# Parallel transformer block: causal ALiBi attention plus a sign-weight linear layer

A Trainium2 kernel in Tile, and a series of changes to it. Each change is traced through the code, then its result is given.

The kernel projects `x` to keys, queries and values, runs causal ALiBi attention per group of four heads, and adds a linear layer whose weights are signs scaled by `alpha`. Projection and linear work live in Python generators: each unit of `fill` advances `pieces["now"]` to its next yield and then every generator in `sides` once, in list order. The attention loop emits `first_scores`, `sums`, the `shifts` chains, `weigh_values` and `second_scores`, with two calls of `fill` in each trip. Under `tc.manual_schedule()` each engine takes its instructions in the order in which the code emits them, and Tile adds the semaphores and hands out slots at first writes. PSUM is split into `ps_s` with five buffers, `ps_f` with two for products and transposes, and `ps_o` with one.

## The kernel

This version passes the check below.

~~~python
from contextlib import ExitStack
import concourse.bass as bass
import concourse.tile as tile
from concourse import mybir
from concourse.masks import make_identity
from concourse._compat import with_exitstack
FP = mybir.dt.float32
FR = mybir.dt.float32r
BF = mybir.dt.bfloat16
AF = mybir.ActivationFunctionType
ALU = mybir.AluOpType
AX = mybir.AxisListType
N_HEADS = 32
HEAD_DIM = 32
CLIP_QKV = 8.0
ALIBI_BIAS_MAX = 8.0
EPS = 1e-5
MASKED = -3.0e38
LOWEST = -3.4e38
@with_exitstack
def parallel_block_kernel(
    ctx: ExitStack,
    tc: tile.TileContext,
    x: bass.AP,
    wqkv_t: bass.AP,
    q_w: bass.AP,
    q_b: bass.AP,
    k_w: bass.AP,
    k_b: bass.AP,
    wout_t: bass.AP,
    wffn_t: bass.AP,
    bias: bass.AP,
    out: bass.AP,
):
    nc = tc.nc
    B, S, D = x.shape
    P = 128
    NT = S // P
    NC = D // P
    HALF = 512
    NH2 = D // HALF
    G = 4
    NQB = S // HALF
    NQ = HALF // P
    LEAD = 3
    RING = 18
    RATE_1, RATE_2 = 1.08, 0.75
    QK_SCALE = HEAD_DIM ** (-0.5)
    slopes = [2.0 ** (-(h + 1) * ALIBI_BIAS_MAX / N_HEADS) for h in range(N_HEADS)]
    ctx.enter_context(tc.manual_schedule())
    const = ctx.enter_context(tc.tile_pool(name="const", bufs=1))
    big = ctx.enter_context(tc.tile_pool(name="big", bufs=1))
    wpool = ctx.enter_context(tc.tile_pool(name="w", bufs=RING))
    group = ctx.enter_context(tc.tile_pool(name="group", bufs=3))
    work = ctx.enter_context(tc.tile_pool(name="work", bufs=2))
    small = ctx.enter_context(tc.tile_pool(name="small", bufs=4))
    dram = ctx.enter_context(tc.tile_pool(name="dram", bufs=2, space=bass.MemoryType.DRAM))
    ps_s = ctx.enter_context(tc.tile_pool(name="ps_s", bufs=5, space=bass.MemoryType.PSUM))
    ps_f = ctx.enter_context(tc.tile_pool(name="ps_f", bufs=2, space=bass.MemoryType.PSUM))
    ps_o = ctx.enter_context(tc.tile_pool(name="ps_o", bufs=1, space=bass.MemoryType.PSUM))
    nc.scalar.preload_act_table_set("natural_log_exp_and_others")
    ident = const.tile([P, P], FP, tag="ident", name="ident")
    make_identity(nc, ident)
    ident_b = const.tile([P, P], BF, tag="ident_b", name="ident_b")
    nc.vector.tensor_copy(ident_b, ident)
    ones_b = const.tile([P, P], BF, tag="ones_b", name="ones_b")
    nc.vector.memset(ones_b, 1.0)
    mean_w = const.tile([P, P], FP, tag="mean_w", name="mean_w")
    nc.vector.memset(mean_w, 1.0 / D)
    eps_t = const.tile([P, 1], FP, tag="eps", name="eps_t")
    nc.vector.memset(eps_t, EPS)
    NO = NT
    rel = const.tile([P, S], FP, tag="rel", name="rel")
    behind = const.tile([P, P], FP, tag="behind", name="behind")
    pos = const.tile([P, G, NT], FP, tag="pos", name="pos")
    off = const.tile([P, NO], FP, tag="off", name="off")
    kpos = const.tile([P, N_HEADS, NO], FP, tag="kpos", name="kpos")
    steep = const.tile([P, N_HEADS, 1], FP, tag="steep", name="steep")
    inv_q = const.tile([P, NC], FP, tag="inv_q", name="inv_q")
    lnp = const.tile([P, 4, NC], FP, tag="lnp", name="lnp")
    lnq = const.tile([P, 2, NC], FP, tag="lnq", name="lnq")
    alpha = const.tile([P, D], FP, tag="alpha", name="alpha")
    shift_b = const.tile([P, NT, P], BF, tag="shift", name="shift_b")
    bias_bc = const.tile([P, D], FP, tag="bias_bc", name="bias_bc")
    def constants():
        nc.gpsimd.iota(
            rel,
            pattern=[[1, S]],
            base=-(S - P),
            channel_multiplier=-1,
            allow_small_or_imprecise_dtypes=True,
        )
        nc.gpsimd.affine_select(
            out=rel,
            in_=rel,
            compare_op=ALU.is_ge,
            fill=MASKED,
            base=S - P,
            pattern=[[-1, S]],
            channel_multiplier=1,
        )
        nc.vector.memset(behind, 0.0)
        nc.gpsimd.affine_select(
            out=behind,
            in_=behind,
            compare_op=ALU.is_ge,
            fill=MASKED,
            base=0,
            pattern=[[1, P]],
            channel_multiplier=-1,
        )
        nc.gpsimd.iota(
            pos,
            pattern=[[0, G * NQB], [P, NT // NQB]],
            base=-(HALF // 2),
            channel_multiplier=1,
            allow_small_or_imprecise_dtypes=True,
        )
        nc.gpsimd.iota(
            off,
            pattern=[[P, NO]],
            base=-(NT - NT // NQB) * P - HALF // 2,
            channel_multiplier=1,
            allow_small_or_imprecise_dtypes=True,
        )
        for h in range(N_HEADS):
            nc.gpsimd.tensor_scalar(kpos[:, h, :], off, slopes[h], None, ALU.mult)
            nc.vector.memset(steep[:, h, :], 1.0 / slopes[h])
            r0 = HEAD_DIM * (h % G)
            nc.vector.memset(
                inv_q[r0 : r0 + HEAD_DIM, h // G : h // G + 1], QK_SCALE / slopes[h]
            )
        for j, src in enumerate((q_w, q_b, k_w, k_b)):
            nc.sync.dma_start(lnp[:, j, :], src)
        for j in range(2):
            nc.vector.tensor_tensor(lnq[:, j, :], lnp[:, j, :], inv_q, ALU.mult)
        nc.gpsimd.memset(shift_b, 0.0)
        nc.gpsimd.dma_start(bias_bc, bias.partition_broadcast(P))
    stream = []
    for b in range(B):
        for what, e0 in (("k", D), ("q", 0), ("v", 2 * D)):
            stream.append((f"{what}{b}", wqkv_t, e0))
    stream.append(("f", wffn_t, 0))
    stream.append(("o", wout_t, 0))
    W = {}
    to_load = [
        (what, src, e0, n, c)
        for what, src, e0 in stream
        for n in range(NH2)
        for c in range(NC)
    ]
    def load_weights(count):
        for _ in range(min(count, len(to_load))):
            what, src, e0, n, c = to_load.pop(0)
            w = wpool.tile([P, HALF], FP, tag="w", name=f"w_{what}_{n}_{c}")
            nc.sync.dma_start(
                w, src[c * P : (c + 1) * P, e0 + n * HALF : e0 + (n + 1) * HALF]
            )
            W[what, n, c] = w
    done = set()
    sides = []
    def advance_sides():
        for s in list(sides):
            if next(s, None) is None:
                sides.remove(s)
    def io_tile(name):
        return work.tile([P, D], FP, tag="io", name=name, bufs=5)
    def raw_tile(name):
        return work.tile([P, D], FP, tag="raw", name=name, bufs=3)
    def fill_tile(name):
        return ps_f.tile([P, HALF], FP, tag="f", name=name)
    def tokens(t):
        return slice(t * P, (t + 1) * P)
    def half(n):
        return slice(n * HALF, (n + 1) * HALF)
    kd, qd, vd, od, xd, part = ({} for _ in range(6))
    for b in range(B):
        for what, d in (("k", kd), ("q", qd), ("o", od), ("x", xd)):
            d[b] = dram.tile([NC, P, S], FP, tag=f"{what}d", name=f"{what}d_{b}")
        vd[b] = dram.tile([S, D], FP, tag="vd", name=f"vd_{b}")
        part[b] = dram.tile([S, D], FP, tag="part", name=f"part_{b}")
    def products(ps, lhs, what, n, last):
        for c in range(NC):
            nc.tensor.matmul(
                ps, lhs[:, c, :], W[what, n, c], start=(c == 0), stop=(c == NC - 1)
            )
            if last:
                load_weights(1)
            if c % 2 == 1 and c < NC - 1:
                yield True
    def stats_of(src, what):
        stats = small.tile([P, NH2, 6], FP, tag="stats", name=f"stats_{what}")
        for n in range(NH2):
            nc.vector.bn_stats(stats[:, n, :], src[:, half(n)])
        return stats
    def spread(stats, what):
        mv = small.tile([P, 2], FP, tag="mv", name=f"mv_{what}")
        nc.vector.bn_aggr(mv, stats.rearrange("p n s -> p (n s)"))
        rstd = small.tile([P, 1], FP, tag="rstd", name=f"rstd_{what}")
        nc.scalar.activation(rstd, mv[:, 1:2], AF.Ln, bias=eps_t)
        nc.scalar.activation(rstd, rstd, AF.Exp, scale=-0.5)
        t = small.tile([P, 1], FP, tag="newton", name=f"newton_{what}")
        nc.gpsimd.tensor_tensor(t, rstd, rstd, ALU.mult)
        nc.gpsimd.tensor_scalar(mv[:, 1:2], mv[:, 1:2], EPS, -0.5, ALU.add, ALU.mult)
        nc.gpsimd.tensor_tensor(t, t, mv[:, 1:2], ALU.mult)
        nc.gpsimd.tensor_scalar(t, t, 1.5, None, ALU.add)
        nc.gpsimd.tensor_tensor(rstd, rstd, t, ALU.mult)
        return mv, rstd
    def transposed(src, c0, what):
        ps = ps_f.tile([P, 4, P], FP, tag="f", name=f"tr_{what}_{c0}")
        for j in range(4):
            nc.tensor.transpose(
                ps[:, j, :], src[:, (c0 + j) * P : (c0 + j + 1) * P], ident
            )
        return ps
    xT = {}
    xin = {}
    def load_x(b, t):
        xin[b, t] = io_tile(f"x_{b}_{t}")
        nc.sync.dma_start(xin[b, t], x[b, tokens(t), :])
    def layernorm(b, t):
        what = f"x{b}_{t}"
        if t == 0:
            xT[b] = big.tile([P, NC, S], FP, tag="big", name=f"xT_{b}")
        src = xin.pop((b, t))
        stats = stats_of(src, what)
        mv, rstd = spread(stats, what)
        yield True
        xn = raw_tile(f"xn_{b}_{t}")
        nc.vector.tensor_scalar(
            xn, src, mv[:, 0:1], rstd, ALU.subtract, ALU.mult
        )
        yield True
        for c0 in range(0, NC, 4):
            ps = transposed(xn, c0, what)
            dst = xT[b][:, c0 : c0 + 4, tokens(t)]
            if c0 == 0:
                nc.scalar.copy(dst, ps)
            else:
                nc.vector.tensor_copy(dst, ps)
            if c0 == 0:
                yield True
        nc.gpsimd.dma_start(
            xd[b][:, :, tokens(t)].rearrange("c p s -> p c s"), xT[b][:, :, tokens(t)]
        )
    def clip(dst, ps):
        nc.vector.tensor_scalar(dst, ps, -CLIP_QKV, CLIP_QKV, ALU.max, ALU.min)
    def to_channels(what, b, t, raw, par, at, d):
        name = f"{what}{b}_{t}"
        stats = stats_of(raw, name)
        mv, rstd = spread(stats, name)
        yield True
        yield True
        nc.vector.tensor_scalar(raw, raw, mv[:, 0:1], rstd, ALU.subtract, ALU.mult)
        yield True
        dst = work.tile([P, NC, P], FP, tag="io", name=f"{what}T_{b}_{t}", bufs=5)
        for c0 in range(0, NC, 4):
            tr = transposed(raw, c0, name)
            for c in range(c0, c0 + 4):
                sc, bi = par[:, at, c : c + 1], par[:, at + 1, c : c + 1]
                if c0 == 0:
                    nc.scalar.activation(
                        dst[:, c, :], tr[:, c - c0, :], AF.Identity, bias=bi, scale=sc
                    )
                else:
                    nc.vector.tensor_scalar(
                        dst[:, c, :], tr[:, c - c0, :], sc, bi, ALU.mult, ALU.add
                    )
            if c0 == 0:
                yield True
        nc.gpsimd.dma_start(d[b][:, :, tokens(t)].rearrange("c p s -> p c s"), dst)
        if t == NT - 1:
            done.add((what, b))
    def keys_or_queries(what, b):
        par, at, d = (lnp, 2, kd) if what == "k" else (lnq, 0, qd)
        if what == "k":
            load_x(b, 0)
            if b == 0:
                load_weights(RING)
            load_x(b, 1)
            for _ in layernorm(b, 0):
                yield True
        for t in range(NT):
            if what == "k" and t + 1 < NT:
                sides.append(layernorm(b, t + 1))
                if t + 2 < NT:
                    load_x(b, t + 2)
            raw = raw_tile(f"{what}raw_{b}_{t}")
            lhs = xT[b][:, :, tokens(t)]
            for n in range(NH2):
                ps = fill_tile(f"mm_{what}{b}_{t}_{n}")
                yield from products(ps, lhs, f"{what}{b}", n, t == NT - 1)
                clip(raw[:, half(n)], ps)
                yield True
            sides.append(to_channels(what, b, t, raw, par, at, d))
    def values(b):
        for t in range(NT):
            dst = io_tile(f"v_{b}_{t}")
            for n in range(NH2):
                ps = fill_tile(f"mm_v{b}_{t}_{n}")
                yield from products(
                    ps, xT[b][:, :, tokens(t)], f"v{b}", n, t == NT - 1
                )
                clip(dst[:, half(n)], ps)
                yield True
            nc.gpsimd.dma_start(vd[b][tokens(t), :], dst)
        done.add(("v", b))
    def binary_linear():
        sg = big.tile([P, NC, D], FR, tag="big", name="sg")
        for n in range(NH2):
            ps = fill_tile(f"ps_a_{n}")
            for c in range(NC):
                w = W["f", n, c]
                aw = raw_tile(f"absw_{n}_{c}")
                nc.vector.scalar_tensor_tensor(
                    aw[:, :HALF], w, -1.0, w, ALU.mult, ALU.max
                )
                nc.scalar.activation(sg[:, c, half(n)], w, AF.Sign)
                load_weights(1)
                nc.tensor.matmul(
                    ps, mean_w, aw[:, :HALF], start=(c == 0), stop=(c == NC - 1)
                )
                yield True
            nc.vector.tensor_copy(alpha[:, half(n)], ps)
        every = [(b, t) for b in range(B) for t in range(NT)]
        ready = {}
        def prepare(b, t):
            xt = work.tile([P, NC, P], FP, tag="io", name=f"xt_{b}_{t}", bufs=5)
            nc.sync.dma_start(xt, xd[b][:, :, tokens(t)].rearrange("c p s -> p c s"))
            xr = io_tile(f"xr_{b}_{t}")
            nc.sync.dma_start(xr, x[b, tokens(t), :])
            yield True
            nc.gpsimd.tensor_tensor(xr, xr, bias_bc, ALU.add)
            hl = []
            for c0 in range(0, NC, 4):
                two = work.tile(
                    [P, 2, 4, P], FR, tag="hl", name=f"hl_{b}_{t}_{c0}", bufs=3
                )
                high, low = two[:, 0, :, :], two[:, 1, :, :]
                whole = xt[:, c0 : c0 + 4, :]
                nc.vector.tensor_copy(high, whole)
                nc.vector.tensor_tensor(low, whole, high.bitcast(FP), ALU.subtract)
                hl.append(two)
                ready[b, t] = xr, hl
                yield True
        for _ in prepare(*every[0]):
            pass
        for a, (b, t) in enumerate(every):
            xr, hl = ready.pop((b, t))
            if a + 1 < len(every):
                sides.append(prepare(*every[a + 1]))
            fo = raw_tile(f"fo_{b}_{t}")
            for n in range(NH2):
                ps = fill_tile(f"mm_f{b}_{t}_{n}")
                for m in range(2 * NC):
                    c = m // 2
                    nc.tensor.matmul(
                        ps,
                        hl[c // 4][:, m % 2, c % 4, :],
                        sg[:, c, half(n)],
                        start=(m == 0),
                        stop=(m == 2 * NC - 1),
                    )
                    if m == 7:
                        yield True
                nc.vector.tensor_tensor(
                    fo[:, half(n)], ps, alpha[:, half(n)], ALU.mult
                )
                yield True
            nc.gpsimd.tensor_tensor(xr, xr, fo, ALU.add)
            nc.gpsimd.dma_start(part[b][tokens(t), :], xr)
    def output(b):
        ot, xr = {}, {}
        def load(t):
            ot[t] = work.tile([P, NC, P], FP, tag="io", name=f"ot_{b}_{t}", bufs=5)
            nc.sync.dma_start(ot[t], od[b][:, :, tokens(t)].rearrange("c p s -> p c s"))
            xr[t] = io_tile(f"po_{b}_{t}")
            nc.sync.dma_start(xr[t], part[b][tokens(t), :])
        load(0)
        for t in range(NT):
            if t + 1 < NT:
                load(t + 1)
            for n in range(NH2):
                ps = fill_tile(f"mm_o{b}_{t}_{n}")
                yield from products(ps, ot[t], "o", n, False)
                dst = xr[t][:, half(n)]
                nc.vector.tensor_tensor(dst, dst, ps, ALU.add)
                yield True
            nc.gpsimd.dma_start(out[b, tokens(t), :], xr[t])
    def before_attention():
        for b in range(B):
            yield from keys_or_queries("k", b)
            yield from keys_or_queries("q", b)
            yield from values(b)
        done.add("projected")
        yield from binary_linear()
        done.add("binary")
    pieces = {"now": before_attention(), "due": 0.0}
    def fill(count):
        pieces["due"] += count
        while pieces["due"] >= 1.0:
            pieces["due"] -= 1.0
            if pieces["now"] is not None and next(pieces["now"], None) is None:
                pieces["now"] = None
            advance_sides()
    def fill_until(what):
        while what not in done:
            fill(1)
    st = {}
    def load_keys(b, g):
        for what, d in (("k", kd), ("q", qd)):
            tile_ = group.tile([P, S], FP, tag=what, name=f"{what}g_{b}_{g}")
            nc.sync.dma_start(tile_, d[b][g])
            st[what, b, g] = tile_
    def load_values(b, g):
        v = group.tile([P, NT, P], FP, tag="v", name=f"vg_{b}_{g}", bufs=2)
        nc.sync.dma_start(
            v, vd[b].rearrange("(t p) d -> p t d", p=P)[:, :, g * P : (g + 1) * P]
        )
        st["v", b, g] = v
    def open_group(b, g):
        for what in ("mx", "nm", "den"):
            st[what, b, g] = small.tile(
                [P, G, NT], FP, tag=what, name=f"{what}_{b}_{g}", bufs=2
            )
    def first_scores(b, g, i, k0):
        L = (i + 1) * P
        n = min(HALF, L - k0)
        q, k = st["q", b, g], st["k", b, g]
        for j in range(G):
            r = slice(32 * j, 32 * j + 32)
            ps = ps_s.tile([P, HALF], FP, tag="s", name=f"s1_{b}_{g}_{i}_{k0}_{j}")
            nc.tensor.matmul(
                ps[:, :n], q[r, tokens(i)], k[r, k0 : k0 + n], start=True, stop=True
            )
            st["s1", j] = ps
        for j in range(G):
            ps = st.pop(("s1", j))
            if k0 == 0:
                st["pr", b, g, i, j] = work.tile(
                    [P, S], FP, tag="pr", name=f"pr_{b}_{g}_{i}_{j}", bufs=5
                )
            pr = st["pr", b, g, i, j]
            o0 = S - L + k0
            m = st["mx", b, g][:, j, i : i + 1]
            nc.vector.tensor_tensor_reduce(
                out=pr[:, k0 : k0 + n],
                in0=ps[:, :n],
                in1=rel[:, o0 : o0 + n],
                scale=slopes[g * G + j],
                scalar=LOWEST if k0 == 0 else m,
                op0=ALU.add,
                op1=ALU.max,
                accum_out=m,
            )
        if k0 + n < L:
            return None
        nm = st["nm", b, g]
        nc.vector.tensor_scalar(nm[:, :, i], st["mx", b, g][:, :, i], -1.0, None, ALU.mult)
        def sums():
            for j in range(G):
                pr = st.pop(("pr", b, g, i, j))
                nc.scalar.activation(
                    pr[:, :L],
                    pr[:, :L],
                    AF.Exp,
                    bias=nm[:, j, i : i + 1],
                    accum_out=st["den", b, g][:, j, i : i + 1],
                )
        return sums
    def shifts(b, g):
        nm, den = st.pop(("nm", b, g)), st.pop(("den", b, g))
        st.pop(("mx", b, g))
        nc.scalar.activation(den, den, AF.Ln)
        yield True
        sh = small.tile([P, G, NT], FP, tag="sh", name=f"sh_{b}_{g}", bufs=2)
        nc.vector.tensor_tensor(sh, nm, den, ALU.subtract)
        nc.vector.tensor_tensor(sh, sh, steep[:, g * G : (g + 1) * G, :].to_broadcast([P, G, NT]), ALU.mult)
        nc.vector.tensor_tensor(sh, sh, pos, ALU.subtract)
        sb = shift_b.rearrange("p i (j r) -> p j i r", j=G)
        for n in range(3):
            nc.vector.tensor_copy(sb[:, :, :, n], sh)
            if n < 2:
                nc.vector.tensor_tensor(sh, sh, sb[:, :, :, n], ALU.subtract)
        yield True
        ps = ps_f.tile([P, NT, P], BF, tag="f", name=f"trs_{b}_{g}")
        for i in range(NT):
            nc.tensor.transpose(ps[:, i, :], shift_b[:, i, :], ident_b)
        rows = small.tile([P, S], BF, tag="rows", name=f"rows_{b}_{g}", bufs=2)
        nc.vector.tensor_copy(rows, ps.rearrange("p i q -> p (i q)"))
        st["rows", b, g] = rows
    def second_scores(b, g, qb, kt):
        q0 = max(kt * P, qb * HALF)
        n = (qb + 1) * HALF - q0
        q, k, rows = st["q", b, g], st["k", b, g], st["rows", b, g]
        banks = [
            ps_s.tile([P, HALF], FP, tag="s", name=f"s2_{b}_{g}_{qb}_{kt}_{j}")
            for j in range(G)
        ]
        for j in range(G):
            r = slice(32 * j, 32 * j + 32)
            nc.tensor.matmul(
                banks[j][:, :n], k[r, tokens(kt)], q[r, q0 : q0 + n], start=True, stop=False
            )
        for j in range(G):
            r = slice(32 * j, 32 * j + 3)
            nc.tensor.matmul(
                banks[j][:, :n], ones_b[r, :], rows[r, q0 : q0 + n], start=False, stop=True
            )
        a = kt - qb * NQ + NT - NQ
        for j in range(G):
            if q0 == kt * P:
                nc.vector.tensor_tensor(banks[j][:, :P], banks[j][:, :P], behind, ALU.add)
        for j in range(G):
            h = g * G + j
            pT = work.tile(
                [P, HALF], FP, tag="pT", name=f"pT_{b}_{g}_{qb}_{kt}_{j}", bufs=8
            )
            nc.scalar.activation(
                pT[:, :n],
                banks[j][:, :n],
                AF.Exp,
                bias=kpos[:, h, a : a + 1],
                scale=slopes[h],
            )
            st["pT", j] = pT
    def weigh_values(b, g, qb, kt):
        q0 = max(kt * P, qb * HALF)
        n = (qb + 1) * HALF - q0
        last = (qb + 1) * NQ - 1
        if kt == 0:
            st["o"] = ps_o.tile([P, HALF], FP, tag="o", name=f"o_{b}_{g}_{qb}")
        po = st["o"]
        v = st["v", b, g]
        for j in range(G):
            nc.tensor.matmul(
                po[32 * j : 32 * j + 32, HALF - n :],
                v[:, kt, 32 * j : 32 * j + 32],
                st.pop(("pT", j))[:, :n],
                start=(kt == 0),
                stop=(kt == last),
            )
        if kt == last:
            ot = work.tile([P, HALF], FP, tag="ot", name=f"o_{b}_{g}_{qb}")
            nc.vector.tensor_copy(ot, st.pop("o"))
            nc.gpsimd.dma_start(od[b][g][:, half(qb)], ot)
            if (g, qb) == (NC - 1, NQB - 1):
                done.add(("o", b))
    first, second = [], []
    groups = [(b, g) for b in range(B) for g in range(NC)]
    for b, g in groups:
        for i in range(NT):
            for k0 in range(0, (i + 1) * P, HALF):
                first.append((b, g, i, k0))
        for qb in range(NQB):
            for kt in range((qb + 1) * NQ):
                second.append((b, g, qb, kt))
    per = len(first) // len(groups)
    lead = per + LEAD
    steps = len(first) + lead + 1
    fill(6)
    constants()
    fill_until(("q", 0))
    load_keys(0, 0)
    fill(20)
    sums, chains = None, []
    turn = B * per * NC // B + lead
    for n in range(steps):
        u, m = n // per, n - lead
        if n % per == per - 4 and u + 1 < len(groups):
            if groups[u + 1][1] == 0:
                fill_until(("q", groups[u + 1][0]))
            load_keys(*groups[u + 1])
        if n % per == 1 and 0 < u <= len(groups):
            fill_until(("v", groups[u - 1][0]))
            load_values(*groups[u - 1])
        if n == turn + 2:
            rest = pieces["now"]
            def after(rest=rest):
                if rest is not None:
                    yield from rest
                yield from output(0)
                done.add("output")
            pieces["now"] = after()
        rate = RATE_1 if n < turn else RATE_2
        if n < len(first):
            if n % per == 0:
                open_group(*groups[u])
            held = first_scores(*first[n])
            if sums is not None:
                sums()
            sums = held
        elif sums is not None:
            sums()
            sums = None
        for c in list(chains):
            if next(c, None) is None:
                chains.remove(c)
        if n % per == 0 and 0 < u <= len(groups):
            chains.append(shifts(*groups[u - 1]))
            next(chains[-1])
        fill(rate)
        if 0 <= m - 1 < len(second):
            weigh_values(*second[m - 1])
        if 0 <= m < len(second):
            second_scores(*second[m])
        fill(rate)
    fill_until("output")
    for _ in output(1):
        advance_sides()
_OUT = ((2, 1024, 1024), "float32")
def kernel(**inputs):
    import numpy as _np
    import concourse.bacc as _bacc
    import concourse.tile as _tile
    from concourse import mybir as _mybir
    from concourse.bass_utils import run_bass_kernel_spmd as _run
    def given(name):
        return _np.asarray(inputs[name])
    def columns(name):
        return _np.ascontiguousarray(given(name).reshape(-1, 128).T)
    def transposed(name):
        return _np.ascontiguousarray(given(name).T)
    laid = {
        "x": _np.ascontiguousarray(given("L0_attn_hidden_states")),
        "wqkv_t": transposed("L0_attn_Wqkv"),
        "q_w": columns("L0_attn_q_ln_w"),
        "q_b": columns("L0_attn_q_ln_b"),
        "k_w": columns("L0_attn_k_ln_w"),
        "k_b": columns("L0_attn_k_ln_b"),
        "wout_t": transposed("L0_attn_Wout"),
        "wffn_t": transposed("L0_ffn_weight_real"),
        "bias": _np.ascontiguousarray(given("L0_ffn_bias")),
    }
    nc = _bacc.Bacc("TRN2", target_bir_lowering=False, num_devices=1)
    arrays, args = {}, []
    for name, a in laid.items():
        arrays[f"in_{name}_dram"] = a
        args.append(
            nc.dram_tensor(
                f"in_{name}_dram", a.shape, _mybir.dt.from_np(a.dtype), kind="ExternalInput"
            ).ap()
        )
    shape, dtype = _OUT
    args.append(
        nc.dram_tensor(
            "out_dram", shape, _mybir.dt.from_np(_np.dtype(dtype)), kind="ExternalOutput"
        ).ap()
    )
    with _tile.TileContext(nc) as tc:
        parallel_block_kernel(tc, *args)
    r = _run(nc, [arrays], core_ids=[0])
    return r.results[0]["out_dram"]
~~~

## The check

Each version is built for the chip and then run in the instruction-level simulator with its race detector on. The run must end, and the outputs must be finite and agree with the reference within bounds. A version can fail by a data race (a PSUM bank conflict among them), a semaphore race, a deadlock, NaN or inf, wrong values, a read of memory that it has not written, or a refusal by the build. The simulator fills memory that was never written with NaN and refuses most reads of bytes that still belong to an earlier tile. Tile gives a tile its slot at its first write; tiles of one tag take their slots in the order in which the code first writes them, while other ready work may be reordered; a deadlock over slots is found when the kernel is built.

## Change 1, to the kernel above

~~~diff
--- before.py
+++ after.py
@@ -366,7 +366,6 @@
                 nc.vector.tensor_tensor(
                     fo[:, half(n)], ps, alpha[:, half(n)], ALU.mult
                 )
-                yield True
             nc.gpsimd.tensor_tensor(xr, xr, fo, ALU.add)
             nc.gpsimd.dma_start(part[b][tokens(t), :], xr)
     def output(b):
@@ -385,7 +384,6 @@
                 yield from products(ps, ot[t], "o", n, False)
                 dst = xr[t][:, half(n)]
                 nc.vector.tensor_tensor(dst, dst, ps, ALU.add)
-                yield True
             nc.gpsimd.dma_start(out[b, tokens(t), :], xr[t])
     def before_attention():
         for b in range(B):
~~~

The change drops the `yield True` after the `alpha` multiply in `binary_linear` and the one after the residual add in `output`, so each token tile spans fewer fill steps. Two things are to be checked: whether `prepare` has set `ready` and appended each `hl` half before `ready.pop` and the matmuls use them, and whether the tiles of `ps_f` that are open together fit its two buffers.

`prepare` loads in its first step, writes the first `hl` tile and sets `ready[b, t] = xr, hl` in its second, and writes the other tile in its third. A token now takes two steps: `m` 0–7 of half 0; then `m` 8–15, the multiply and `m` 0–7 of half 1. The rest of half 1 falls in the next token's step one. The next token's `prepare` is appended in step one, so `ready` is set in step two, ahead of `ready.pop`. Its second tile joins the same list in the new token's step one, and `hl[1]` is indexed in step two. That tile takes the slot of the old token's first tile, whose last reader is already emitted, so three buffers hold.

In `ps_f` the multiply stands before half 1's tile, and the add in `output` before the next product tile. At every yield at most one product tile is open. `transposed` and `shifts` are each followed by the readers of their tile in the same step, so each wait for a slot is on an instruction earlier in the code.

Verdict: it passes the check.

Result: the version passed the check.

## Change 2, on top of change 1

~~~diff
--- before.py
+++ after.py
@@ -233,13 +233,12 @@
         yield True
         for c0 in range(0, NC, 4):
             ps = transposed(xn, c0, what)
+            yield True
             dst = xT[b][:, c0 : c0 + 4, tokens(t)]
             if c0 == 0:
                 nc.scalar.copy(dst, ps)
             else:
                 nc.vector.tensor_copy(dst, ps)
-            if c0 == 0:
-                yield True
         nc.gpsimd.dma_start(
             xd[b][:, :, tokens(t)].rearrange("c p s -> p c s"), xT[b][:, :, tokens(t)]
         )
@@ -366,6 +365,7 @@
                 nc.vector.tensor_tensor(
                     fo[:, half(n)], ps, alpha[:, half(n)], ALU.mult
                 )
+                yield True
             nc.gpsimd.tensor_tensor(xr, xr, fo, ALU.add)
             nc.gpsimd.dma_start(part[b][tokens(t), :], xr)
     def output(b):
@@ -384,6 +384,7 @@
                 yield from products(ps, ot[t], "o", n, False)
                 dst = xr[t][:, half(n)]
                 nc.vector.tensor_tensor(dst, dst, ps, ALU.add)
+                yield True
             nc.gpsimd.dma_start(out[b, tokens(t), :], xr[t])
     def before_attention():
         for b in range(B):
~~~

The change puts a yield between each transpose and its copy in `layernorm`, in place of the single yield after the first copy, and restores the yields in `binary_linear` and `output`. Two things are to be checked: whether `ps_f`'s two buffers suffice when `layernorm`'s tile is held beside a product tile and `to_channels`' transposes, and whether `xT` is written before the next token's products read it.

Take token tile 1 of the first batch's keys, eight steps long. After each step `to_channels` of tile 0 advances, then `layernorm` of tile 2. Step 3 transposes `layernorm`'s first group. In step 4 half 0 is clipped, `to_channels` transposes and reads its first group, and `layernorm` copies its first group and transposes its second, whose copy now lies behind a yield. Step 5 opens half 1's product tile with `c` 0 and 1. Both `ps_f` buffers are taken: an unfinished product and `layernorm`'s second tile.

`to_channels` then asks for its second tile. The product needs `c` 2–7, which follow these transposes on the tensor engine. `layernorm`'s tile needs `nc.vector.tensor_copy(dst, ps)`, which follows on the vector engine the four `tensor_scalar` that read the missing tile. Two slots, each held by work queued behind the request, so nothing moves.

`xT` itself is in order: a tile's `layernorm` is emitted in full before that tile's products.

Verdict: it deadlocks.

Result: the version deadlocked.

~~~text
DeadlockException: Deadlock detected!
Tile tr_k0_0_4_428 (needed by I-429, InstMatmult from kernel.py::212) is waiting for a slot of tag 'f' of pool 'ps_f' (bufs=2); all of that tag's slots are held by mm_k0_1_1_425, tr_x0_2_4_420.
If the tiles on a line above must be live at the same time, raise bufs= for their tag or give some of them another tag.
  line 649, in kernel: with _tile.TileContext(nc) as tc:
~~~

## Change 3, on top of change 1

~~~diff
--- before.py
+++ after.py
@@ -58,7 +58,6 @@
     ps_s = ctx.enter_context(tc.tile_pool(name="ps_s", bufs=5, space=bass.MemoryType.PSUM))
     ps_f = ctx.enter_context(tc.tile_pool(name="ps_f", bufs=2, space=bass.MemoryType.PSUM))
     ps_o = ctx.enter_context(tc.tile_pool(name="ps_o", bufs=1, space=bass.MemoryType.PSUM))
-    nc.scalar.preload_act_table_set("natural_log_exp_and_others")
     ident = const.tile([P, P], FP, tag="ident", name="ident")
     make_identity(nc, ident)
     ident_b = const.tile([P, P], BF, tag="ident_b", name="ident_b")
@@ -75,12 +74,14 @@
     pos = const.tile([P, G, NT], FP, tag="pos", name="pos")
     off = const.tile([P, NO], FP, tag="off", name="off")
     kpos = const.tile([P, N_HEADS, NO], FP, tag="kpos", name="kpos")
-    steep = const.tile([P, N_HEADS, 1], FP, tag="steep", name="steep")
+    steep = const.tile([P, N_HEADS, NT], FP, tag="steep", name="steep")
     inv_q = const.tile([P, NC], FP, tag="inv_q", name="inv_q")
     lnp = const.tile([P, 4, NC], FP, tag="lnp", name="lnp")
     lnq = const.tile([P, 2, NC], FP, tag="lnq", name="lnq")
     alpha = const.tile([P, D], FP, tag="alpha", name="alpha")
-    shift_b = const.tile([P, NT, P], BF, tag="shift", name="shift_b")
+    shift_b = [
+        const.tile([P, NT, P], BF, tag=f"shift{n}", name=f"shift_b{n}") for n in range(2)
+    ]
     bias_bc = const.tile([P, D], FP, tag="bias_bc", name="bias_bc")
     def constants():
         nc.gpsimd.iota(
@@ -134,7 +135,8 @@
             nc.sync.dma_start(lnp[:, j, :], src)
         for j in range(2):
             nc.vector.tensor_tensor(lnq[:, j, :], lnp[:, j, :], inv_q, ALU.mult)
-        nc.gpsimd.memset(shift_b, 0.0)
+        for n in range(2):
+            nc.gpsimd.memset(shift_b[n], 0.0)
         nc.gpsimd.dma_start(bias_bc, bias.partition_broadcast(P))
     stream = []
     for b in range(B):
@@ -186,7 +188,7 @@
             )
             if last:
                 load_weights(1)
-            if c % 2 == 1 and c < NC - 1:
+            if c % 2 == 1:
                 yield True
     def stats_of(src, what):
         stats = small.tile([P, NH2, 6], FP, tag="stats", name=f"stats_{what}")
@@ -199,12 +201,6 @@
         rstd = small.tile([P, 1], FP, tag="rstd", name=f"rstd_{what}")
         nc.scalar.activation(rstd, mv[:, 1:2], AF.Ln, bias=eps_t)
         nc.scalar.activation(rstd, rstd, AF.Exp, scale=-0.5)
-        t = small.tile([P, 1], FP, tag="newton", name=f"newton_{what}")
-        nc.gpsimd.tensor_tensor(t, rstd, rstd, ALU.mult)
-        nc.gpsimd.tensor_scalar(mv[:, 1:2], mv[:, 1:2], EPS, -0.5, ALU.add, ALU.mult)
-        nc.gpsimd.tensor_tensor(t, t, mv[:, 1:2], ALU.mult)
-        nc.gpsimd.tensor_scalar(t, t, 1.5, None, ALU.add)
-        nc.gpsimd.tensor_tensor(rstd, rstd, t, ALU.mult)
         return mv, rstd
     def transposed(src, c0, what):
         ps = ps_f.tile([P, 4, P], FP, tag="f", name=f"tr_{what}_{c0}")
@@ -233,20 +229,20 @@
         yield True
         for c0 in range(0, NC, 4):
             ps = transposed(xn, c0, what)
+            yield True
             dst = xT[b][:, c0 : c0 + 4, tokens(t)]
             if c0 == 0:
                 nc.scalar.copy(dst, ps)
             else:
                 nc.vector.tensor_copy(dst, ps)
-            if c0 == 0:
-                yield True
         nc.gpsimd.dma_start(
             xd[b][:, :, tokens(t)].rearrange("c p s -> p c s"), xT[b][:, :, tokens(t)]
         )
     def clip(dst, ps):
         nc.vector.tensor_scalar(dst, ps, -CLIP_QKV, CLIP_QKV, ALU.max, ALU.min)
-    def to_channels(what, b, t, raw, par, at, d):
+    def to_channels(what, b, t, raw, ps, par, at, d):
         name = f"{what}{b}_{t}"
+        clip(raw[:, half(1)], ps)
         stats = stats_of(raw, name)
         mv, rstd = spread(stats, name)
         yield True
@@ -256,6 +252,7 @@
         dst = work.tile([P, NC, P], FP, tag="io", name=f"{what}T_{b}_{t}", bufs=5)
         for c0 in range(0, NC, 4):
             tr = transposed(raw, c0, name)
+            yield True
             for c in range(c0, c0 + 4):
                 sc, bi = par[:, at, c : c + 1], par[:, at + 1, c : c + 1]
                 if c0 == 0:
@@ -266,8 +263,6 @@
                     nc.vector.tensor_scalar(
                         dst[:, c, :], tr[:, c - c0, :], sc, bi, ALU.mult, ALU.add
                     )
-            if c0 == 0:
-                yield True
         nc.gpsimd.dma_start(d[b][:, :, tokens(t)].rearrange("c p s -> p c s"), dst)
         if t == NT - 1:
             done.add((what, b))
@@ -290,9 +285,9 @@
             for n in range(NH2):
                 ps = fill_tile(f"mm_{what}{b}_{t}_{n}")
                 yield from products(ps, lhs, f"{what}{b}", n, t == NT - 1)
-                clip(raw[:, half(n)], ps)
-                yield True
-            sides.append(to_channels(what, b, t, raw, par, at, d))
+                if n == 0:
+                    clip(raw[:, half(0)], ps)
+            sides.append(to_channels(what, b, t, raw, ps, par, at, d))
     def values(b):
         for t in range(NT):
             dst = io_tile(f"v_{b}_{t}")
@@ -302,7 +297,6 @@
                     ps, xT[b][:, :, tokens(t)], f"v{b}", n, t == NT - 1
                 )
                 clip(dst[:, half(n)], ps)
-                yield True
             nc.gpsimd.dma_start(vd[b][tokens(t), :], dst)
         done.add(("v", b))
     def binary_linear():
@@ -361,7 +355,7 @@
                         start=(m == 0),
                         stop=(m == 2 * NC - 1),
                     )
-                    if m == 7:
+                    if m % 8 == 7:
                         yield True
                 nc.vector.tensor_tensor(
                     fo[:, half(n)], ps, alpha[:, half(n)], ALU.mult
@@ -473,9 +467,9 @@
         yield True
         sh = small.tile([P, G, NT], FP, tag="sh", name=f"sh_{b}_{g}", bufs=2)
         nc.vector.tensor_tensor(sh, nm, den, ALU.subtract)
-        nc.vector.tensor_tensor(sh, sh, steep[:, g * G : (g + 1) * G, :].to_broadcast([P, G, NT]), ALU.mult)
+        nc.vector.tensor_tensor(sh, sh, steep[:, g * G : (g + 1) * G, :], ALU.mult)
         nc.vector.tensor_tensor(sh, sh, pos, ALU.subtract)
-        sb = shift_b.rearrange("p i (j r) -> p j i r", j=G)
+        sb = shift_b[g % 2].rearrange("p i (j r) -> p j i r", j=G)
         for n in range(3):
             nc.vector.tensor_copy(sb[:, :, :, n], sh)
             if n < 2:
@@ -483,7 +477,7 @@
         yield True
         ps = ps_f.tile([P, NT, P], BF, tag="f", name=f"trs_{b}_{g}")
         for i in range(NT):
-            nc.tensor.transpose(ps[:, i, :], shift_b[:, i, :], ident_b)
+            nc.tensor.transpose(ps[:, i, :], shift_b[g % 2][:, i, :], ident_b)
         rows = small.tile([P, S], BF, tag="rows", name=f"rows_{b}_{g}", bufs=2)
         nc.vector.tensor_copy(rows, ps.rearrange("p i q -> p (i q)"))
         st["rows", b, g] = rows
~~~

The change moves yields, hands the second product tile to `to_channels`, doubles `shift_b`, widens `steep`, and drops the Newton step and table preload. Two things are to be checked: whether the larger `steep` and second `shift_b` fit in SBUF beside the other pools, and whether every `ps_f` tile held across a yield can be released without waiting on a later `ps_f` tile.

`steep` grows from 128 to 1,024 bytes per partition, and the second `shift_b` adds 8 · 128 · 2 = 2,048. With tiles padded to 32 bytes `const` comes to 20,896, `big` to 32,768, `w` to 36,864, `group` to 32,768 and `work` to 86,016: in all 209,312. The Trainium skill's page "SBUF — State Buffer" gives about 208 KiB usable, 212,992, so no more than 3,680 remain. `small`, the last SBUF pool, needs 5,632 even without `newton`; `rows` alone is 4,096. It does not fit.

The `ps_f` place is broken as well. At `n` = 27 `layernorm`'s second tile finds one buffer under a product whose clip follows a yield and the other under `to_channels`' first tile, also read after a yield. `second_scores` stands in between on the tensor, vector and scalar engines, so neither is read. Scheduling runs on leaving `TileContext`; the pools close earlier, when `parallel_block_kernel` returns, so the space is missed first.

Verdict: the build refuses it.

Result: the version was refused by the build.

~~~text
ValueError: Not enough space for pool "small" with 5.5 kb per partition, max_allocated=0 in MemoryType.SB. There was 3.4375 kb per partition left
  Pool allocated at kernel.py:56
  line 643, in kernel: parallel_block_kernel(tc, *args)
~~~

## Change 4, on top of change 1

~~~diff
--- before.py
+++ after.py
@@ -302,7 +302,6 @@
                     ps, xT[b][:, :, tokens(t)], f"v{b}", n, t == NT - 1
                 )
                 clip(dst[:, half(n)], ps)
-                yield True
             nc.gpsimd.dma_start(vd[b][tokens(t), :], dst)
         done.add(("v", b))
     def binary_linear():
@@ -361,11 +360,12 @@
                         start=(m == 0),
                         stop=(m == 2 * NC - 1),
                     )
-                    if m == 7:
+                    if m % 8 == 7:
                         yield True
                 nc.vector.tensor_tensor(
                     fo[:, half(n)], ps, alpha[:, half(n)], ALU.mult
                 )
+                yield True
             nc.gpsimd.tensor_tensor(xr, xr, fo, ALU.add)
             nc.gpsimd.dma_start(part[b][tokens(t), :], xr)
     def output(b):
@@ -384,6 +384,7 @@
                 yield from products(ps, ot[t], "o", n, False)
                 dst = xr[t][:, half(n)]
                 nc.vector.tensor_tensor(dst, dst, ps, ALU.add)
+                yield True
             nc.gpsimd.dma_start(out[b, tokens(t), :], xr[t])
     def before_attention():
         for b in range(B):
~~~

The change drops the yield after the clip in `values`, yields after both eights of matmuls in `binary_linear`, and restores the yields after its multiply and in `output`. Two things are to be checked: whether `prepare`'s writes to `hl` get one of three buffers without blocking work that the pending matmuls need, and whether a `ps_f` tile held past its last matmul leaves room for the tile of `shifts`.

A token of `binary_linear` now has six steps. The next token's `prepare` loads in step 1, writes its first `hl` tile in step 2 and its second in step 3. By then the three `hl` buffers hold both tiles of the current token and the first of the next. The earliest comes free after `m` 0–7 of half 1, in step 4, so `nc.vector.tensor_copy(high, whole)` waits on tensor work later in the code.

Batch 0's token 4 makes step 3 in the first `fill` at `n` = 114, past `turn` = 111. `due` is left at 0.01, so the second `fill` reaches 0.76 and emits nothing. Before step 4 thus stand `second_scores` with `kt` = 3 and `first_scores`, four `ps_s` tiles each against five buffers. The sixth tile waits. The first four need the `behind` add, the fifth its `tensor_tensor_reduce`; both queue behind the copy on the vector engine, and step 4 queues behind the sixth on the tensor engine. The circle is closed.

The held product still leaves `shifts` one `ps_f` buffer.

Verdict: it deadlocks.

Result: the version deadlocked.

~~~text
DeadlockException: Deadlock detected!
Tile xt_0_7_8909 (needed by I-8910, InstDMACopy from kernel.py::328) is waiting for a slot of tag 'io' of pool 'work' (bufs=5); all of that tag's slots are held by xr_0_4_8215, xr_0_5_8439, xr_0_6_8667, xt_0_5_8437, xt_0_6_8665.
Tile hl_0_5_4_8502 (needed by I-8503, InstTensorCopy from kernel.py::340) is waiting for a slot of tag 'hl' of pool 'work' (bufs=3); all of that tag's slots are held by hl_0_4_0_8258, hl_0_4_4_8290, hl_0_5_0_8478.
Tile s1_1_1_5_512_1_8535 (needed by I-8536, InstMatmult from kernel.py::432) is waiting for a slot of tag 's' of pool 'ps_s' (bufs=5); all of that tag's slots are held by s1_1_1_5_512_0_8533, s2_1_0_0_3_0_8509, s2_1_0_0_3_1_8510, s2_1_0_0_3_2_8511, s2_1_0_0_3_3_8512.
[cut]
~~~

## Change 5, to the kernel above

~~~diff
--- before.py
+++ after.py
@@ -58,7 +58,6 @@
     ps_s = ctx.enter_context(tc.tile_pool(name="ps_s", bufs=5, space=bass.MemoryType.PSUM))
     ps_f = ctx.enter_context(tc.tile_pool(name="ps_f", bufs=2, space=bass.MemoryType.PSUM))
     ps_o = ctx.enter_context(tc.tile_pool(name="ps_o", bufs=1, space=bass.MemoryType.PSUM))
-    nc.scalar.preload_act_table_set("natural_log_exp_and_others")
     ident = const.tile([P, P], FP, tag="ident", name="ident")
     make_identity(nc, ident)
     ident_b = const.tile([P, P], BF, tag="ident_b", name="ident_b")
@@ -75,7 +74,7 @@
     pos = const.tile([P, G, NT], FP, tag="pos", name="pos")
     off = const.tile([P, NO], FP, tag="off", name="off")
     kpos = const.tile([P, N_HEADS, NO], FP, tag="kpos", name="kpos")
-    steep = const.tile([P, N_HEADS, 1], FP, tag="steep", name="steep")
+    steep = const.tile([P, N_HEADS, NT], FP, tag="steep", name="steep")
     inv_q = const.tile([P, NC], FP, tag="inv_q", name="inv_q")
     lnp = const.tile([P, 4, NC], FP, tag="lnp", name="lnp")
     lnq = const.tile([P, 2, NC], FP, tag="lnq", name="lnq")
~~~

The change removes the activation-table preload and gives `steep` `NT` columns per head instead of one, leaving its `to_broadcast` in place. Two things are to be checked: whether the larger `steep` still fits in SBUF beside the other pools, and whether every activation function finds its table loaded without the call to `preload_act_table_set`.

`steep` goes from [P, 32, 1] to [P, 32, 8] in fp32, from 128 to 1,024 bytes per partition. Tiles are padded to 32 bytes. `const` then holds 18,848; `big` 32,768; `w` 18 · 2,048 = 36,864; `group` 12,288 + 12,288 + 8,192 = 32,768. `work` holds 86,016: sixteen buffers of 4,096 in `io`, `raw`, `hl` and `pr`, ten of 2,048 in `pT` and `ot`. Together that is 207,264.

The Trainium skill's page "SBUF — State Buffer" puts the usable part at about 208 KiB, 212,992 bytes, so no more than 5,728 remain for `small`. Its tags need 256 for `stats`, 128 each for `mv`, `rstd` and `newton`, 256 each for `mx`, `nm`, `den` and `sh`, and 4,096 for `rows`: 5,760. The last SBUF pool cannot be placed.

The tables are no obstacle, because the build puts a load before every activation that needs one. The broadcast of `steep` to its own shape is harmless too. The space alone stops the build.

Verdict: the build refuses it.

Result: the version was refused by the build.

~~~text
ValueError: Not enough space for pool "small" with 5.625 kb per partition, max_allocated=0 in MemoryType.SB. There was 5.4375 kb per partition left
  Pool allocated at kernel.py:56
  line 650, in kernel: parallel_block_kernel(tc, *args)
~~~

## Change 6, on top of change 1

~~~diff
--- before.py
+++ after.py
@@ -58,7 +58,6 @@
     ps_s = ctx.enter_context(tc.tile_pool(name="ps_s", bufs=5, space=bass.MemoryType.PSUM))
     ps_f = ctx.enter_context(tc.tile_pool(name="ps_f", bufs=2, space=bass.MemoryType.PSUM))
     ps_o = ctx.enter_context(tc.tile_pool(name="ps_o", bufs=1, space=bass.MemoryType.PSUM))
-    nc.scalar.preload_act_table_set("natural_log_exp_and_others")
     ident = const.tile([P, P], FP, tag="ident", name="ident")
     make_identity(nc, ident)
     ident_b = const.tile([P, P], BF, tag="ident_b", name="ident_b")
@@ -199,12 +198,6 @@
         rstd = small.tile([P, 1], FP, tag="rstd", name=f"rstd_{what}")
         nc.scalar.activation(rstd, mv[:, 1:2], AF.Ln, bias=eps_t)
         nc.scalar.activation(rstd, rstd, AF.Exp, scale=-0.5)
-        t = small.tile([P, 1], FP, tag="newton", name=f"newton_{what}")
-        nc.gpsimd.tensor_tensor(t, rstd, rstd, ALU.mult)
-        nc.gpsimd.tensor_scalar(mv[:, 1:2], mv[:, 1:2], EPS, -0.5, ALU.add, ALU.mult)
-        nc.gpsimd.tensor_tensor(t, t, mv[:, 1:2], ALU.mult)
-        nc.gpsimd.tensor_scalar(t, t, 1.5, None, ALU.add)
-        nc.gpsimd.tensor_tensor(rstd, rstd, t, ALU.mult)
         return mv, rstd
     def transposed(src, c0, what):
         ps = ps_f.tile([P, 4, P], FP, tag="f", name=f"tr_{what}_{c0}")
@@ -302,7 +295,6 @@
                     ps, xT[b][:, :, tokens(t)], f"v{b}", n, t == NT - 1
                 )
                 clip(dst[:, half(n)], ps)
-                yield True
             nc.gpsimd.dma_start(vd[b][tokens(t), :], dst)
         done.add(("v", b))
     def binary_linear():
@@ -361,7 +353,7 @@
                         start=(m == 0),
                         stop=(m == 2 * NC - 1),
                     )
-                    if m == 7:
+                    if m % 8 == 7:
                         yield True
                 nc.vector.tensor_tensor(
                     fo[:, half(n)], ps, alpha[:, half(n)], ALU.mult
@@ -384,6 +376,7 @@
                 yield from products(ps, ot[t], "o", n, False)
                 dst = xr[t][:, half(n)]
                 nc.vector.tensor_tensor(dst, dst, ps, ALU.add)
+                yield True
             nc.gpsimd.dma_start(out[b, tokens(t), :], xr[t])
     def before_attention():
         for b in range(B):
~~~

The change removes the table preload, the Newton step in `spread` and the yield in `values`, adds a yield after the last matmul of each `binary_linear` product, and restores the one in `output`. Two things are to be checked: whether `rstd` from `Ln` and `Exp` alone keeps the output within bounds, and whether `prepare` fills `hl` in time and within its three buffers.

`rstd` comes from `AF.Ln` with `bias=eps_t` and `AF.Exp` with `scale=-0.5`. The Newton lines scaled it by a factor near one, and no later reader needs their change to `mv[:, 1:2]`. The Trainium skill's page "ScalarE: Activation LUTs" measures `exp` within 165 ULP on [1, 2), about 2e-5 relative, and says a back-end pass loads each table that is needed, so the preload is not required. The same `AF.Exp` and `AF.Ln` already give the softmax weights and `den` uncorrected; a row scale off by that much stays within the same precision.

A token of `binary_linear` has four steps: `m` 0–7; `m` 8–15; the multiply with `m` 0–7 of half 1; `m` 8–15. `prepare` loads in step 1, writes its first `hl` tile and `ready` in step 2, its second tile in step 3. The first is the third buffer in use. The second takes the buffer whose last readers, `m` 0–7 of half 1, were emitted just before it. Both exist before `ready.pop`. In `ps_f` the finished product holds one buffer over a yield and `shifts` may take the other; the readers of both are emitted before the next product tile is asked for.

Verdict: it passes the check.

Result: the version passed the check.

## Change 7, on top of change 6

~~~diff
--- before.py
+++ after.py
@@ -358,6 +358,7 @@
                 nc.vector.tensor_tensor(
                     fo[:, half(n)], ps, alpha[:, half(n)], ALU.mult
                 )
+                yield True
             nc.gpsimd.tensor_tensor(xr, xr, fo, ALU.add)
             nc.gpsimd.dma_start(part[b][tokens(t), :], xr)
     def output(b):
~~~

The change adds a yield after the `alpha` multiply in `binary_linear`, giving three fill steps per half instead of two. Two things are to be checked: whether the next token's second `hl` tile can get one of three buffers without the vector engine holding up work ahead of the matmuls that free it, and whether `io` tiles loaded by `prepare` stay within five buffers.

Per half there are now three steps: `m` 0–7, `m` 8–15, the multiply. The next token's `prepare` writes its second `hl` tile behind the first multiply, in step 3. The buffers then hold two tiles of the current token and one of the next, and the oldest is last read by `m` 0–7 of half 1, step 4.

374 steps precede the first token, so token 4's step 3 is number 401. 156 run before the loop, 239 in the 222 calls at 1.08, and the first `fill` at `n` = 114 makes the 401st. `due` is 0.01; the second call, at 0.75, makes none. Hence `second_scores` with `kt` = 3 and then `first_scores` come before step 4: eight `ps_s` tiles for five buffers. The tensor engine stops at the sixth. Five are held for the `behind` adds and a `tensor_tensor_reduce`, which stand on the vector engine behind the copy into `hl`. That copy needs step 4, behind the sixth tile.

`io` holds by count: `xr` of the current token, a new pair and one tile being stored make four of five.

Verdict: it deadlocks.

Result: the version deadlocked.

~~~text
DeadlockException: Deadlock detected!
Tile xt_0_7_8620 (needed by I-8621, InstDMACopy from kernel.py::321) is waiting for a slot of tag 'io' of pool 'work' (bufs=5); all of that tag's slots are held by xr_0_4_7926, xr_0_5_8150, xr_0_6_8378, xt_0_5_8148, xt_0_6_8376.
Tile hl_0_5_4_8213 (needed by I-8214, InstTensorCopy from kernel.py::333) is waiting for a slot of tag 'hl' of pool 'work' (bufs=3); all of that tag's slots are held by hl_0_4_0_7969, hl_0_4_4_8001, hl_0_5_0_8189.
Tile s1_1_1_5_512_1_8246 (needed by I-8247, InstMatmult from kernel.py::425) is waiting for a slot of tag 's' of pool 'ps_s' (bufs=5); all of that tag's slots are held by s1_1_1_5_512_0_8244, s2_1_0_0_3_0_8220, s2_1_0_0_3_1_8221, s2_1_0_0_3_2_8222, s2_1_0_0_3_3_8223.
[cut]
~~~

## Change 8, on top of change 6

~~~diff
--- before.py
+++ after.py
@@ -74,12 +74,14 @@
     pos = const.tile([P, G, NT], FP, tag="pos", name="pos")
     off = const.tile([P, NO], FP, tag="off", name="off")
     kpos = const.tile([P, N_HEADS, NO], FP, tag="kpos", name="kpos")
-    steep = const.tile([P, N_HEADS, 1], FP, tag="steep", name="steep")
+    steep = const.tile([P, N_HEADS, NT], FP, tag="steep", name="steep")
     inv_q = const.tile([P, NC], FP, tag="inv_q", name="inv_q")
     lnp = const.tile([P, 4, NC], FP, tag="lnp", name="lnp")
     lnq = const.tile([P, 2, NC], FP, tag="lnq", name="lnq")
     alpha = const.tile([P, D], FP, tag="alpha", name="alpha")
-    shift_b = const.tile([P, NT, P], BF, tag="shift", name="shift_b")
+    shift_b = [
+        const.tile([P, NT, P], BF, tag=f"shift{n}", name=f"shift_b{n}") for n in range(2)
+    ]
     bias_bc = const.tile([P, D], FP, tag="bias_bc", name="bias_bc")
     def constants():
         nc.gpsimd.iota(
@@ -133,7 +135,8 @@
             nc.sync.dma_start(lnp[:, j, :], src)
         for j in range(2):
             nc.vector.tensor_tensor(lnq[:, j, :], lnp[:, j, :], inv_q, ALU.mult)
-        nc.gpsimd.memset(shift_b, 0.0)
+        for n in range(2):
+            nc.gpsimd.memset(shift_b[n], 0.0)
         nc.gpsimd.dma_start(bias_bc, bias.partition_broadcast(P))
     stream = []
     for b in range(B):
@@ -165,7 +168,7 @@
     def io_tile(name):
         return work.tile([P, D], FP, tag="io", name=name, bufs=5)
     def raw_tile(name):
-        return work.tile([P, D], FP, tag="raw", name=name, bufs=3)
+        return work.tile([P, D], FP, tag="raw", name=name, bufs=2)
     def fill_tile(name):
         return ps_f.tile([P, HALF], FP, tag="f", name=name)
     def tokens(t):
@@ -185,7 +188,7 @@
             )
             if last:
                 load_weights(1)
-            if c % 2 == 1 and c < NC - 1:
+            if c % 2 == 1:
                 yield True
     def stats_of(src, what):
         stats = small.tile([P, NH2, 6], FP, tag="stats", name=f"stats_{what}")
@@ -226,20 +229,20 @@
         yield True
         for c0 in range(0, NC, 4):
             ps = transposed(xn, c0, what)
+            yield True
             dst = xT[b][:, c0 : c0 + 4, tokens(t)]
             if c0 == 0:
                 nc.scalar.copy(dst, ps)
             else:
                 nc.vector.tensor_copy(dst, ps)
-            if c0 == 0:
-                yield True
         nc.gpsimd.dma_start(
             xd[b][:, :, tokens(t)].rearrange("c p s -> p c s"), xT[b][:, :, tokens(t)]
         )
     def clip(dst, ps):
         nc.vector.tensor_scalar(dst, ps, -CLIP_QKV, CLIP_QKV, ALU.max, ALU.min)
-    def to_channels(what, b, t, raw, par, at, d):
+    def to_channels(what, b, t, raw, ps, par, at, d):
         name = f"{what}{b}_{t}"
+        clip(raw[:, half(1)], ps)
         stats = stats_of(raw, name)
         mv, rstd = spread(stats, name)
         yield True
@@ -249,6 +252,7 @@
         dst = work.tile([P, NC, P], FP, tag="io", name=f"{what}T_{b}_{t}", bufs=5)
         for c0 in range(0, NC, 4):
             tr = transposed(raw, c0, name)
+            yield True
             for c in range(c0, c0 + 4):
                 sc, bi = par[:, at, c : c + 1], par[:, at + 1, c : c + 1]
                 if c0 == 0:
@@ -259,8 +263,6 @@
                     nc.vector.tensor_scalar(
                         dst[:, c, :], tr[:, c - c0, :], sc, bi, ALU.mult, ALU.add
                     )
-            if c0 == 0:
-                yield True
         nc.gpsimd.dma_start(d[b][:, :, tokens(t)].rearrange("c p s -> p c s"), dst)
         if t == NT - 1:
             done.add((what, b))
@@ -283,9 +285,9 @@
             for n in range(NH2):
                 ps = fill_tile(f"mm_{what}{b}_{t}_{n}")
                 yield from products(ps, lhs, f"{what}{b}", n, t == NT - 1)
-                clip(raw[:, half(n)], ps)
-                yield True
-            sides.append(to_channels(what, b, t, raw, par, at, d))
+                if n == 0:
+                    clip(raw[:, half(0)], ps)
+            sides.append(to_channels(what, b, t, raw, ps, par, at, d))
     def values(b):
         for t in range(NT):
             dst = io_tile(f"v_{b}_{t}")
@@ -376,7 +378,6 @@
                 yield from products(ps, ot[t], "o", n, False)
                 dst = xr[t][:, half(n)]
                 nc.vector.tensor_tensor(dst, dst, ps, ALU.add)
-                yield True
             nc.gpsimd.dma_start(out[b, tokens(t), :], xr[t])
     def before_attention():
         for b in range(B):
@@ -466,9 +467,9 @@
         yield True
         sh = small.tile([P, G, NT], FP, tag="sh", name=f"sh_{b}_{g}", bufs=2)
         nc.vector.tensor_tensor(sh, nm, den, ALU.subtract)
-        nc.vector.tensor_tensor(sh, sh, steep[:, g * G : (g + 1) * G, :].to_broadcast([P, G, NT]), ALU.mult)
+        nc.vector.tensor_tensor(sh, sh, steep[:, g * G : (g + 1) * G, :], ALU.mult)
         nc.vector.tensor_tensor(sh, sh, pos, ALU.subtract)
-        sb = shift_b.rearrange("p i (j r) -> p j i r", j=G)
+        sb = shift_b[g % 2].rearrange("p i (j r) -> p j i r", j=G)
         for n in range(3):
             nc.vector.tensor_copy(sb[:, :, :, n], sh)
             if n < 2:
@@ -476,7 +477,7 @@
         yield True
         ps = ps_f.tile([P, NT, P], BF, tag="f", name=f"trs_{b}_{g}")
         for i in range(NT):
-            nc.tensor.transpose(ps[:, i, :], shift_b[:, i, :], ident_b)
+            nc.tensor.transpose(ps[:, i, :], shift_b[g % 2][:, i, :], ident_b)
         rows = small.tile([P, S], BF, tag="rows", name=f"rows_{b}_{g}", bufs=2)
         nc.vector.tensor_copy(rows, ps.rearrange("p i q -> p (i q)"))
         st["rows", b, g] = rows
~~~

The change widens `steep`, doubles `shift_b`, cuts `raw` to two buffers, hands the second product tile to `to_channels`, and moves yields so that transposes are held across them. Two things are to be checked: whether product and transpose tiles held across yields can always obtain and release `ps_f`'s two buffers, and whether two `raw` buffers serve `raw`, `xn`, `aw` and `fo` in their order of first write.

A key tile of the second batch takes eight steps. In step 3 `layernorm` transposes its first group. Step 4 ends the product of half 0, whose clip now follows the yield. `to_channels` then transposes its first group into the buffer that `nc.scalar.copy(dst, ps)` empties, and yields before reading it. `layernorm` next asks for its second tile. The two `ps_f` buffers hold the product and `to_channels`' tile, and both are read only in step 5.

For tile 3, step 4 is the 228th step, made by the first `fill` at `n` = 27. `second_scores` with `kt` = 0 follows before the next `fill`. Its matmuls queue on the tensor engine behind the waiting transposes. The `behind` add waits for them on the vector engine, ahead of the clip. `AF.Exp` waits for them on the scalar engine, ahead of `to_channels`' activations. Neither buffer is emptied, so the transposes never start.

The `raw` buffers, taken in turn by `raw` and `xn`, would hold back the clip as well, since both tiles are last read by transposes that are stuck or queued behind the stuck ones; the circle closes without them.

Verdict: it deadlocks.

Result: the version deadlocked.

~~~text
DeadlockException: Deadlock detected!
Tile tr_x1_4_4_2715 (needed by I-2716, InstMatmult from kernel.py::208) is waiting for a slot of tag 'f' of pool 'ps_f' (bufs=2); all of that tag's slots are held by mm_k1_3_0_2593, tr_k1_2_0_2709.
If the tiles on a line above must be live at the same time, raise bufs= for their tag or give some of them another tag.
  line 642, in kernel: with _tile.TileContext(nc) as tc:
~~~

## Change 9, on top of change 6

~~~diff
--- before.py
+++ after.py
@@ -165,7 +165,7 @@
     def io_tile(name):
         return work.tile([P, D], FP, tag="io", name=name, bufs=5)
     def raw_tile(name):
-        return work.tile([P, D], FP, tag="raw", name=name, bufs=3)
+        return work.tile([P, D], FP, tag="raw", name=name, bufs=2)
     def fill_tile(name):
         return ps_f.tile([P, HALF], FP, tag="f", name=name)
     def tokens(t):
@@ -185,7 +185,7 @@
             )
             if last:
                 load_weights(1)
-            if c % 2 == 1 and c < NC - 1:
+            if c % 2 == 1:
                 yield True
     def stats_of(src, what):
         stats = small.tile([P, NH2, 6], FP, tag="stats", name=f"stats_{what}")
@@ -226,6 +226,7 @@
         yield True
         for c0 in range(0, NC, 4):
             ps = transposed(xn, c0, what)
+            yield True
             dst = xT[b][:, c0 : c0 + 4, tokens(t)]
             if c0 == 0:
                 nc.scalar.copy(dst, ps)
@@ -295,6 +296,7 @@
                     ps, xT[b][:, :, tokens(t)], f"v{b}", n, t == NT - 1
                 )
                 clip(dst[:, half(n)], ps)
+                yield True
             nc.gpsimd.dma_start(vd[b][tokens(t), :], dst)
         done.add(("v", b))
     def binary_linear():
@@ -353,11 +355,12 @@
                         start=(m == 0),
                         stop=(m == 2 * NC - 1),
                     )
-                    if m % 8 == 7:
+                    if m == 7:
                         yield True
                 nc.vector.tensor_tensor(
                     fo[:, half(n)], ps, alpha[:, half(n)], ALU.mult
                 )
+                yield True
             nc.gpsimd.tensor_tensor(xr, xr, fo, ALU.add)
             nc.gpsimd.dma_start(part[b][tokens(t), :], xr)
     def output(b):
~~~

The change cuts `raw` to two buffers, adds yields in `products`, `values` and after each `layernorm` transpose, and moves the second `binary_linear` yield behind the multiply. Two things are to be checked: whether `layernorm`'s held `ps_f` tile can be copied out without waiting on a `to_channels` tile that needs its slot, and whether `raw` and `xn` tiles can take turns in two buffers.

In key tile 1 of the first batch, `products` yields after `c` = 7, so step 4 ends half 0's matmuls and the clip waits for step 5. In step 3 `layernorm` of tile 2 transposed its first group and yielded. In step 4 `to_channels` of tile 0, first in `sides`, asks for its first transpose tile. The two `ps_f` buffers hold the finished product and `layernorm`'s tile.

`layernorm`'s tile is read by `nc.scalar.copy(dst, ps)`, emitted after `to_channels`' four activations on the scalar engine. Those read the tile that has no buffer. So this slot stays held.

The product is read by `clip(raw[:, half(n)], ps)`, the first write of tile 1's `raw`. Of the two `raw` buffers one holds tile 0's `raw`, waiting for the very transposes that are stuck, and one holds `xn` of tile 2, whose second group is transposed later on the tensor engine. The clip waits for the transposes, the transposes wait for the clip's slot. Both ways out are shut.

Verdict: it deadlocks.

Result: the version deadlocked.

~~~text
DeadlockException: Deadlock detected!
Tile tr_k0_0_0_384 (needed by I-385, InstMatmult from kernel.py::205) is waiting for a slot of tag 'f' of pool 'ps_f' (bufs=2); all of that tag's slots are held by mm_k0_1_0_350, tr_x0_2_0_376.
Tile kraw_0_1_349 (needed by I-394, InstTensorScalarPtr from kernel.py::241) is waiting for a slot of tag 'raw' of pool 'work' (bufs=2); all of that tag's slots are held by kraw_0_0_189, xn_0_2_371.
If the tiles on a line above must be live at the same time, raise bufs= for their tag or give some of them another tag.
  line 644, in kernel: with _tile.TileContext(nc) as tc:
~~~

## Change 10, on top of change 6

~~~diff
--- before.py
+++ after.py
@@ -295,6 +295,7 @@
                     ps, xT[b][:, :, tokens(t)], f"v{b}", n, t == NT - 1
                 )
                 clip(dst[:, half(n)], ps)
+                yield True
             nc.gpsimd.dma_start(vd[b][tokens(t), :], dst)
         done.add(("v", b))
     def binary_linear():
@@ -353,11 +354,12 @@
                         start=(m == 0),
                         stop=(m == 2 * NC - 1),
                     )
-                    if m % 8 == 7:
+                    if m == 7:
                         yield True
                 nc.vector.tensor_tensor(
                     fo[:, half(n)], ps, alpha[:, half(n)], ALU.mult
                 )
+                yield True
             nc.gpsimd.tensor_tensor(xr, xr, fo, ALU.add)
             nc.gpsimd.dma_start(part[b][tokens(t), :], xr)
     def output(b):
~~~

The change restores the yield after the clip in `values` and moves the second yield of each `binary_linear` half from before the `alpha` multiply to after it. Two things are to be checked: whether `prepare`'s `hl` tiles are written before the matmuls that read them and within three buffers, and whether the `ps_f` tiles of `values`, the pending sides and `shifts` fit two buffers at every yield.

A token of `binary_linear` has four steps: `m` 0–7 of half 0; `m` 8–15 and the multiply; `m` 0–7 of half 1; `m` 8–15 and the multiply. The next token's `prepare` is appended in step 1 and loads there. In step 2 it writes its first `hl` tile, the third in use, and sets `ready`. In step 3 it writes its second, into the buffer whose last readers, `m` 0–7 of half 1, stand just before it on the tensor engine. Both are in the list before `ready.pop`, and Tile orders the matmuls after the writes.

In `values` a product tile is filled over four steps and its clip is emitted before the last yield, so no second product is open. Of the sides only `to_channels` of the last query tile remains; each of its transpose tiles is read in the step that writes it. `shifts` likewise follows its transposes with the copy to `rows`. One open product and one passing tile make two buffers, and each wait is on earlier code.

Verdict: it passes the check.

Result: the version passed the check.

## Change 11, to the kernel above

~~~diff
--- before.py
+++ after.py
@@ -266,8 +266,6 @@
                     nc.vector.tensor_scalar(
                         dst[:, c, :], tr[:, c - c0, :], sc, bi, ALU.mult, ALU.add
                     )
-            if c0 == 0:
-                yield True
         nc.gpsimd.dma_start(d[b][:, :, tokens(t)].rearrange("c p s -> p c s"), dst)
         if t == NT - 1:
             done.add((what, b))
~~~

The change removes the yield between the two groups of transposes in `to_channels`, so both groups, the store and the `done` mark fall in one step. Two things are to be checked: whether both `transposed` tiles can pass through `ps_f` in one step beside an open product tile, and whether `kd` and `qd` are written before `load_keys` reads them, given the earlier `done` mark.

After `transposed` the loop over `c` reads all four columns of `tr`: on the scalar engine for `c0 == 0`, on the vector engine otherwise. The merged step emits four transposes, four activations, four transposes, four `tensor_scalar`. It runs as the fourth step behind a product half, whose `c` 6 and 7 and `clip` are already emitted. The second `tr` therefore waits for that clip or for the four activations, all earlier in the code. `layernorm`'s second group, next in `sides`, also transposes and copies in one step. No transpose tile crosses a yield, so `shifts` finds a buffer beside an open product.

The store into `d[b]` stands before `done.add((what, b))`. `fill_until(("q", 0))` returns after that step, and `load_keys` emits its loads then. The keys' last store is emitted during the first query tile. `kd` and `qd` are tiles of the pool `dram`, so Tile makes each load wait for the completion of the stores it reads. The mark moves to an earlier step, but still follows the last store.

Verdict: it passes the check.

Result: the version passed the check.

## Change 12, on top of change 1

~~~diff
--- before.py
+++ after.py
@@ -238,15 +238,14 @@
                 nc.scalar.copy(dst, ps)
             else:
                 nc.vector.tensor_copy(dst, ps)
-            if c0 == 0:
-                yield True
         nc.gpsimd.dma_start(
             xd[b][:, :, tokens(t)].rearrange("c p s -> p c s"), xT[b][:, :, tokens(t)]
         )
     def clip(dst, ps):
         nc.vector.tensor_scalar(dst, ps, -CLIP_QKV, CLIP_QKV, ALU.max, ALU.min)
-    def to_channels(what, b, t, raw, par, at, d):
+    def to_channels(what, b, t, raw, ps, par, at, d):
         name = f"{what}{b}_{t}"
+        clip(raw[:, half(1)], ps)
         stats = stats_of(raw, name)
         mv, rstd = spread(stats, name)
         yield True
@@ -256,6 +255,7 @@
         dst = work.tile([P, NC, P], FP, tag="io", name=f"{what}T_{b}_{t}", bufs=5)
         for c0 in range(0, NC, 4):
             tr = transposed(raw, c0, name)
+            yield True
             for c in range(c0, c0 + 4):
                 sc, bi = par[:, at, c : c + 1], par[:, at + 1, c : c + 1]
                 if c0 == 0:
@@ -290,9 +290,9 @@
             for n in range(NH2):
                 ps = fill_tile(f"mm_{what}{b}_{t}_{n}")
                 yield from products(ps, lhs, f"{what}{b}", n, t == NT - 1)
-                clip(raw[:, half(n)], ps)
-                yield True
-            sides.append(to_channels(what, b, t, raw, par, at, d))
+                if n == 0:
+                    clip(raw[:, half(0)], ps)
+            sides.append(to_channels(what, b, t, raw, ps, par, at, d))
     def values(b):
         for t in range(NT):
             dst = io_tile(f"v_{b}_{t}")
@@ -302,7 +302,6 @@
                     ps, xT[b][:, :, tokens(t)], f"v{b}", n, t == NT - 1
                 )
                 clip(dst[:, half(n)], ps)
-                yield True
             nc.gpsimd.dma_start(vd[b][tokens(t), :], dst)
         done.add(("v", b))
     def binary_linear():
@@ -366,6 +365,7 @@
                 nc.vector.tensor_tensor(
                     fo[:, half(n)], ps, alpha[:, half(n)], ALU.mult
                 )
+                yield True
             nc.gpsimd.tensor_tensor(xr, xr, fo, ALU.add)
             nc.gpsimd.dma_start(part[b][tokens(t), :], xr)
     def output(b):
@@ -384,6 +384,7 @@
                 yield from products(ps, ot[t], "o", n, False)
                 dst = xr[t][:, half(n)]
                 nc.vector.tensor_tensor(dst, dst, ps, ALU.add)
+                yield True
             nc.gpsimd.dma_start(out[b, tokens(t), :], xr[t])
     def before_attention():
         for b in range(B):
~~~

The change moves the second clip of keys and queries into `to_channels`, adds a yield after each of its transposes, drops yields in `layernorm`, `keys_or_queries` and `values`, and restores two others. Two things are to be checked: whether product and transpose tiles held across steps can always release `ps_f`'s two buffers, and whether three `raw` buffers cover the longer life of each `raw` tile beside `xn`.

A key or query tile now has six steps. `to_channels` clips half 1 in its first, holds its first transpose tile from step 4 to 5 and its second from step 6 to the next tile's step 1. One product is open beside each. The activations of step 5 empty the buffer that step 6 takes. In the next step 1 the new product waits for `tensor_scalar` reads emitted in that same step, behind vector work fed by instructions earlier than that product.

After a step 6 the `rows` copy of `shifts` would stand ahead of those reads. It comes at `n` = 14, 26, 38 and 50. 125 steps precede the loop and each call adds 1.08, so 155, 181, 207 and 233 have run: steps 1, 3, 5 and 1. By `n` = 62 `to_channels` has ended.

A `raw` tile lives from its clip in step 4 to the transposes in the next tile's step 6, `xn` from step 2 to 3. At most two of these are live at once, so three buffers hold.

Verdict: it passes the check.

Result: the version passed the check.
